# A change to a kernel

A Trainium2 kernel in raw Bass. Each change is traced through the code before it is run; then its result is given, and at the end why.

## The inputs

From the reference program:

~~~python
kernel_name = 'mk_gps_d2_gnn_r16_7c58ec'
~~~

The reference program's inputs, by name, type and shape:

~~~text
x: float32 [6250, 256]
src: int32 [100000]
dst: int32 [100000]
edge_weight: float32 [100000]
L0_gnn_w1: float32 [256, 256]
L0_gnn_gamma1: float32 [256]
L0_gnn_beta1: float32 [256]
L0_gnn_w2: float32 [256, 256]
L0_gnn_eps_weight: float32 [1]
L0_gnn_gamma_h: float32 [256]
L0_gnn_beta_h: float32 [256]
L0_mix_Wq: float32 [4, 256, 256]
L0_mix_Wk: float32 [4, 256, 256]
L0_mix_Wv: float32 [4, 256, 256]
L0_mix_Wo: float32 [4, 256, 256]
L0_mix_bo: float32 [4, 256]
L0_mix_ln1_g: float32 [4, 256]
L0_mix_ln1_b: float32 [4, 256]
L0_mix_W1: float32 [4, 256, 1024]
L0_mix_b1: float32 [4, 1024]
L0_mix_W2: float32 [4, 1024, 256]
L0_mix_b2: float32 [4, 256]
L0_mix_ln2_g: float32 [4, 256]
L0_mix_ln2_b: float32 [4, 256]
L0_ffn_router_w: float32 [8, 256]
L0_ffn_w1: float32 [8, 256, 256]
L0_ffn_b1: float32 [8, 256]
L0_ffn_w2: float32 [8, 256, 256]
L0_ffn_b2: float32 [8, 256]
L1_gnn_W_layer: float32 [256, 256]
L1_gnn_b_layer: float32 [256]
L1_gnn_w_a1: float32 [1, 256]
L1_gnn_b_a1: float32 [1]
L1_gnn_w_a2: float32 [1, 256]
L1_gnn_b_a2: float32 [1]
L1_mix_ln1_g: float32 [256]
L1_mix_ln1_b: float32 [256]
L1_mix_Wx: float32 [256, 256]
L1_mix_bx: float32 [256]
L1_mix_Wq: float32 [32, 4]
L1_mix_Wk: float32 [32, 4]
L1_mix_Wv: float32 [32, 32]
L1_mix_Wo: float32 [256, 256]
L1_mix_bo: float32 [256]
L1_mix_ln2_g: float32 [256]
L1_mix_ln2_b: float32 [256]
L1_mix_W1: float32 [256, 1024]
L1_mix_b1: float32 [1024]
L1_mix_W2: float32 [1024, 256]
L1_mix_b2: float32 [256]
L1_ffn_attention_mask: float32 [8, 1, 1, 256]
L1_ffn_wr: float32 [256, 1]
L1_ffn_br: float32 [1]
L1_ffn_w1: float32 [256, 1024]
L1_ffn_b1: float32 [1024]
L1_ffn_w2: float32 [1024, 256]
L1_ffn_b2: float32 [256]
~~~

## The kernel

This version passes the check below. Parts that the changes do not touch are left out, as marked.

~~~python
from contextlib import ExitStack, contextmanager
import numpy as np
import concourse.bass as bass
from concourse import mybir
F32 = mybir.dt.float32
I32 = mybir.dt.int32
BF16 = mybir.dt.bfloat16
ALU = mybir.AluOpType
ACT = mybir.ActivationFunctionType
AX_X = mybir.AxisListType.X
ds = bass.ds
P = 128
N = 6250
D = 256
# ... lines 15 to 18 left out
NCH = N // CW
# ... lines 20 to 29 left out
class Phase:
# ... lines 31 to 36 left out
    def sb(self, name, shape, dt=F32):
        return self.ctx.enter_context(self.nc.sbuf_tensor(f"{self.name}_{name}", shape, dt))
    def ps(self, name, shape, dt=F32):
        return self.ctx.enter_context(self.nc.psum_tensor(f"{self.name}_{name}", shape, dt))
    def sem(self, name):
        s = self.nc.alloc_semaphore(f"{self.name}_{name}")
        self.sems.append(s)
        return s
# ... lines 45 to 114 left out
HB = NODES // P
PB = 4
NB = 110
# ... lines 118 to 122 left out
class Edges:
    def __init__(self, nc, scratch, keep, sums, orders, table_d):
        def sb(ctx, name, shape, dt=F32):
            return ctx.enter_context(nc.sbuf_tensor(f"edges_{name}", shape, dt))
        self.nc, self.orders, self.table_d = nc, orders, table_d
        self.place = [None, sb(keep, "place1", [P, ET], I32)]
        self.record = [None, sb(keep, "record1", [P, ET, 3])]
        self.acc, self.bucket = sb(sums, "acc", [P, HB, D + 1]), sb(scratch, "bucket", [1, NPR], I32)
        self.rec, self.idx = sb(scratch, "rec", [P, ST, 3]), sb(scratch, "idx", [P, ST], I32)
        self.one = [sb(scratch, f"one{b}", [P, 2 * PB, P]) for b in range(2)]
# ... lines 133 to 140 left out
        sem = lambda name: nc.alloc_semaphore(f"edges_{name}")
# ... lines 142 to 144 left out
        self.landed = [sem(f"landed{q}") for q in range(GR)]
        self.scaled, self.onehot, self.summed, self.added = (sem(n) for n in ("scaled", "onehot", "summed", "added"))
    def dve_rank(self, dve, v):
        vec, mask, run = self.nc.vector, self.mask, self.run
# ... lines 149 to 166 left out
    def dve_place(self, dve):
        vec, rank_i = self.nc.vector, self.place[1]
# ... lines 169 to 220 left out
    def dve_select(self, dve, n):
# ... lines 222 to 225 left out
        T8 = 2 * PB
        self.nc.vector.tensor_tensor(self.one[n % 2][:, :, :], self.iota_t[:, None, :].to_broadcast([P, T8, P]),
                                     self.rec[:, n * T8:(n + 1) * T8, 0:1].to_broadcast([P, T8, P]), ALU.is_equal).then_inc(self.onehot, 1)
    def dve_add(self, dve, u, s_ps):
        h = dve.value_load(self.bucket[0:1, u:u + 1], min_val=0, max_val=HB - 1)
        dve.wait_ge(self.summed, u + 1)
        if u:
            dve.wait_ge(self.added, u)
        self.nc.vector.tensor_tensor(self.acc[:, ds(h, 1), :], self.acc[:, ds(h, 1), :], s_ps[u % 2][:, None, 0:D + 1], ALU.add).then_inc(self.added, 1)
# ... lines 235 to 242 left out
    def pe_sum(self, pe, u, s_ps):
        n, k = u // PB, u % PB
        if k == 0:
            pe.wait_ge(self.onehot, n + 1)
            pe.wait_ge(self.scaled, n + 1)
        if u >= 2:
            pe.wait_ge(self.added, u - 1)
        for t in range(2):
            mm = self.nc.tensor.matmul(s_ps[u % 2][:, 0:D + 1], self.one[n % 2][:, 2 * k + t, :], self.g[n % GR][:, 2 * k + t, :], start=(t == 0), stop=(t == 1))
        mm.then_inc(self.summed, 1)
def open_stage(nc, name, x_d, table_d, keys, weights, orders, edges, c_d):
    S = range(2)
    with Phase(nc, name) as ph:
# ... lines 256 to 262 left out
        ident, eps_t = ph.sb("ident", [P, P]), ph.sb("eps", [P, 1])
# ... lines 264 to 272 left out
        above, less = ([ph.sb(f"{n}{s}", [P, w]) for s in S] for n, w in (("above", HB + 1), ("less", HB)))
# ... lines 274 to 281 left out
        split, counted, summed, laid = ([ph.sem(f"{n}{s}") for s in S] for n in ("split", "counted", "summed", "laid"))
        masked, scanned, picked, placed, signed = ph.sem("masked"), ph.sem("scanned"), ph.sem("picked"), ph.sem("placed"), ph.sem("signed")
# ... lines 284 to 492 left out
    def __init__(self, nc, ph, x, ident, turned_ps, gain, offset, eps=1e-5, by_exp=False, depth=2, read=None):
        self.depth, self.read = depth, read
        self.nc, self.x, self.ident, self.ps, self.gain, self.offset, self.by_exp, self.eps = nc, x, ident, turned_ps, gain, offset, by_exp, eps
# ... lines 496 to 555 left out
def attend_rows(nc, name, span, edges, first, x_d, qT_d, mixer, c_d, gain_d, offset_d, wq_d, wk_d, wv_d, wo_d, bo_d):
    KH, KP, R, scale = 2, P, 32, 32 ** -0.25
    NQ = D // R
    with SpanPhase(nc, name, span) as ph:
        x = [ph.sb(f"x{b}", [TT, 2, D]) for b in range(2)]
        ident, blocks, eighth, bo, diag = ph.sb("ident", [P, P]), ph.sb("blocks", [KP, KH, P]), ph.sb("eighth", [P, P]), ph.sb("bo", [P, 2]), ph.sb("diag", [P, 2, P])
# ... lines 562 to 565 left out
        kmax, run, nbias, fade, ksum = ([ph.sb(f"{n}{b}", [KP, KH]) for b in range(2)] for n in ("kmax", "run", "nbias", "fade", "ksum"))
# ... lines 567 to 573 left out
        s_ps = [ph.ps(f"s_ps{k}", [P, 512]) for k in range(2)]
# ... lines 575 to 679 left out
        def _(act):
# ... lines 681 to 686 left out
            for c in range(NCH):
# ... lines 688 to 697 left out
                last.then_inc(faded, 1)
# ... lines 699 to 702 left out
                nc.scalar.activation(qe[b][:], qs[b][:], ACT.Exp, scale=scale).then_inc(q_exp, 1)
                if c + 2 < NCH:
                    ln.act_root(act, c + 2, b)
                if c:
                    act.wait_ge(qT_made, c - 1 + NOW)
                    act.wait_ge(q_saved[1 - b], (c - 1) // 2 * 16 + 16)
                    nc.scalar.activation(qT[1 - b][:, :, :], qTps, ACT.Copy).then_inc(qT_copied, 1)
                act.wait_ge(ekT_made, c + NOW)
                act.wait_ge(sum_made, c + OLD)
                nc.scalar.activation(ekT[b][:, :, :], ekps, ACT.Copy).then_inc(ekT_copied, 1)
# ... lines 713 to 716 left out
            nc.scalar.activation(qT[(NCH - 1) % 2][:, :, :], qTps, ACT.Copy).then_inc(qT_copied, 1)
# ... lines 718 to 723 left out
            nc.scalar.activation(mixer[:, :, :], ekT_ps[:, :].rearrange("p (h e) -> p h e", h=2), ACT.Copy).then_inc(kept, 1)
            act.wait_ge(kept, 1)
        @block.vector
        def _(dve):
# ... lines 728 to 740 left out
            def added(c, k):
# ... lines 742 to 750 left out
            for c in range(NCH):
# ... lines 752 to 754 left out
                nc.vector.tensor_reduce(kmax[b][:, :], kps, AX_X, ALU.max).then_inc(k_maxed, 1)
                dve.wait_ge(k_maxed, c + NOW)
                dve.wait_ge(k_run, c + PREV)
                dve.wait_ge(faded, c + PREV)
# ... lines 759 to 761 left out
                nc.vector.tensor_scalar(nbias[b][:, :], run[b][:, :], -scale, None, ALU.mult).then_inc(k_bias, 1)
# ... lines 763 to 765 left out
                nc.vector.tensor_reduce(qmax[b][:, :], qps, AX_X, ALU.max).then_inc(q_maxed, 1)
                dve.wait_ge(q_maxed, c + NOW)
                dve.wait_ge(q_exp, c + OLD)
                nc.vector.tensor_tensor(qs[b][:], qps, qmax[b][:, :].unsqueeze(2).to_broadcast([TT, 2 * NQ, R]), ALU.subtract).then_inc(q_less, 1)
# ... lines 770 to 777 left out
                nc.vector.tensor_reduce(qsum[b][:, :], qe[b][:], AX_X, ALU.add).then_inc(q_summed, 1)
# ... lines 779 to 783 left out
                nc.vector.tensor_tensor(qn[b][:], qe[b][:], qrec[b][:, :].unsqueeze(2).to_broadcast([TT, 2 * NQ, R]), ALU.mult).then_inc(q_normed, 1)
                added(c, 2)
                dve.wait_ge(faded, c + NOW)
# ... lines 787 to 800 left out
            nc.vector.tensor_tensor(sumt[:, :, :], sumt[:, :, :], rtotal[:, :].unsqueeze(2).to_broadcast([KP, KH, D]), ALU.mult).then_inc(ended, 1)
            dve.wait_ge(folded, 1)
            nc.vector.tensor_tensor(ctxT[:, :, :], k_ps[:, 0:KH * P].rearrange("p (h d) -> p h d", h=KH), blocks[:, :, :], ALU.mult).then_inc(masked, 1)
def forward_rows(nc, name, span, edges, first, rank, KH, KP, x_d, qT_d, mixer, out_d, c_d, gain_d, offset_d, w1_d, b1_d, w2_d, b2_d):
    F = 4 * D
    FG = F // P
    with (SpanPhase(nc, name, span) if span else Phase(nc, name)) as ph:
# ... lines 808 to 813 left out
        ident, ones, diag, b2row = ph.sb("ident", [P, P]), ph.sb("ones", [P, TT]), ph.sb("diag", [P, 2, P]), ph.sb("b2row", [TT, D])
# ... lines 815 to 817 left out
        s_ps = [ph.ps(f"s_ps{k}", [P, 512]) for k in range(2)]
# ... lines 819 to 830 left out
        def _(sp):
            for b in range(2):
                sp.sem_inc(saved[b], 16)
            def load(c, b):
                sp.dma_start(q[b][:, :, :], qT_d[:, :, ds(c * CW, CW)]).then_inc(loaded[b], 16)
# ... lines 836 to 915 left out
        def _(dve):
# ... lines 917 to 924 left out
            def plus_bias(c, b):
                dve.wait_ge(y_added, c + OLD)
                nc.vector.tensor_tensor(xb[b][:, :, :], x[b][:, :, :], b2row[:, None, :].to_broadcast([TT, 2, D]), ALU.add).then_inc(b2_added, 1)
            def added(c, k):
# ... lines 929 to 964 left out
def attend_low(nc, name, span, x_d, qT_d, mixer, c_d, gain_d, offset_d, wx_d, bx_d, wq_d, wk_d, wv_d, wo_d, bo_d):
    KP, R, NQ = 32, 4, 8
    with SpanPhase(nc, name, span) as ph:
        x = [ph.sb(f"x{b}", [TT, 2, D]) for b in range(3)]
        ident, blocks, eighth, diag = ph.sb("ident", [P, P]), ph.sb("blocks", [KP, D]), ph.sb("eighth", [P, KP]), ph.sb("diag", [P, 2, P])
# ... lines 970 to 975 left out
        kmax, run, nbias, fade, ksum = ([ph.sb(f"{n}{b}", [KP, 1]) for b in range(2)] for n in ("kmax", "run", "nbias", "fade", "ksum"))
# ... lines 977 to 986 left out
        (k_made, q_made, ekT_made, sum_made, qT_made, k_maxed, k_run, k_bias, q_plus, q_maxed, q_less, q_exp, q_summed, q_rec, q_normed, k_exp, faded,
         ekT_copied, qT_copied, sum_added, total_added) = (ph.loop_sem(n) for n in (
             "k_made", "q_made", "ekT_made", "sum_made", "qT_made", "k_maxed", "k_run", "k_bias", "q_plus", "q_maxed", "q_less", "q_exp", "q_summed",
             "q_rec", "q_normed", "k_exp", "faded", "ekT_copied", "qT_copied", "sum_added", "total_added"))
        started, ended, turned, scaled, fed_made, fed_plus, ctx_made, masked, ctx_turned, ctx_copied, mixed, kept = (ph.sem(n) for n in (
            "started", "ended", "turned", "scaled", "fed_made", "fed_plus", "ctx_made", "masked", "ctx_turned", "ctx_copied", "mixed", "kept"))
        ln = RowNorm(nc, ph, x, ident, turn_ps, gain, offset, by_exp=True, depth=3, read=sum_made)
# ... lines 994 to 1000 left out
        def _(sp):
# ... lines 1002 to 1008 left out
            def save(c):
                sp.wait_ge(qT_copied, c + NOW)
                sp.dma_start(qT_d[:, :, ds(c * CW, CW)], qT[c % 2][:, :, :]).then_inc(q_saved[c % 2], 16)
# ... lines 1012 to 1096 left out
        def _(act):
# ... lines 1098 to 1101 left out
            nc.scalar.activation(wxT[:, :, :], k_ps[:, :].rearrange("p (k f) -> p k f", k=2), ACT.Copy).then_inc(prepared, 1)
            act.wait_ge(prep, 2)
            nc.scalar.activation(fold[:, :, :], q_ps[:, 0:2 * P].rearrange("p (i j) -> p i j", i=2)[:, :, 0:2 * KP], ACT.Copy).then_inc(folded, 1)
            nc.scalar.activation(bq[:, :], q_ps[0:TT, 2 * P:2 * P + KP], ACT.Copy).then_inc(folded, 1)
# ... lines 1106 to 1108 left out
            for c in range(NCH):
# ... lines 1110 to 1113 left out
                nc.scalar.activation(ek[b][:, :], kps, ACT.Exp, bias=nbias[b][:, 0:1], accum_out=ksum[b][:, 0:1]).then_inc(k_exp, 1)
                act.wait_ge(sum_added, c + OLD)
                nc.scalar.activation(fade[b][:, :], run[1 - b][:, :], ACT.Exp, bias=nbias[b][:, 0:1]).then_inc(faded, 1)
# ... lines 1117 to 1120 left out
                nc.scalar.activation(qe[b][:], qs[b][:], ACT.Exp).then_inc(q_exp, 1)
                if c + 2 < NCH:
                    ln.act_root(act, c + 2, b)
                if c:
                    act.wait_ge(qT_made, c - 1 + NOW)
                    act.wait_ge(q_saved[1 - b], (c - 1) // 2 * 16 + 16)
                    nc.scalar.activation(qT[1 - b][:, 0, :], qTps, ACT.Copy).then_inc(qT_copied, 1)
                act.wait_ge(ekT_made, c + NOW)
                act.wait_ge(sum_made, c + OLD)
                nc.scalar.activation(ekT[b][:, :, :], ekps, ACT.Copy).then_inc(ekT_copied, 1)
            act.wait_ge(qT_made, NCH - 1 + NOW)
            act.wait_ge(q_saved[(NCH - 1) % 2], (NCH - 1) // 2 * 16 + 16)
            nc.scalar.activation(qT[(NCH - 1) % 2][:, 0, :], qTps, ACT.Copy).then_inc(qT_copied, 1)
            act.wait_ge(turned, 1)
            for k in range(2):
                last = nc.scalar.activation(means[:, k, :], k_ps[:, k * P:k * P + KP], ACT.Identity, bias=offset[:, k:k + 1], scale=gain[:, k:k + 1])
# ... lines 1137 to 1142 left out
            nc.scalar.activation(ctxT[:, :, :], k_ps[:, 0:2 * P].rearrange("p (k d) -> p k d", k=2)[:, :, 0:KP], ACT.Copy).then_inc(ctx_copied, 1)
            act.wait_ge(mixed, 1)
            nc.scalar.activation(mixer[0:KP, 0, :], ekT_ps[0:KP, 0:D], ACT.Copy).then_inc(kept, 1)
            act.wait_ge(kept, 1)
        @block.vector
        def _(dve):
# ... lines 1149 to 1167 left out
            def sums_added(c, b):
                dve.wait_ge(sum_made, c + NOW)
                dve.wait_ge(sum_added, c + PREV)
                nc.vector.scalar_tensor_tensor(sumt[:, :], sumt[:, :], fade[b][:, 0:1], sums, ALU.mult, ALU.add).then_inc(sum_added, 1)
            dve.wait_ge(started, 7)
            dve.wait_ge(folded, 2)
            for c in range(NCH):
# ... lines 1175 to 1177 left out
                nc.vector.tensor_reduce(kmax[b][:, :], kps, AX_X, ALU.max).then_inc(k_maxed, 1)
                dve.wait_ge(k_maxed, c + NOW)
                dve.wait_ge(k_run, c + PREV)
                dve.wait_ge(faded, c + PREV)
# ... lines 1182 to 1187 left out
                nc.vector.tensor_tensor(qb[b][:].rearrange("p (t g) r -> p t (g r)", t=2), q_ps[0:TT, 0:2 * KP].rearrange("p (t j) -> p t j", t=2),
                                        bq[:, None, :].to_broadcast([TT, 2, KP]), ALU.add).then_inc(q_plus, 1)
                dve.wait_ge(q_plus, c + NOW)
                nc.vector.tensor_reduce(qmax[b][:, :], qb[b][:], AX_X, ALU.max).then_inc(q_maxed, 1)
# ... lines 1192 to 1196 left out
                nc.vector.tensor_tensor(qs[b][:], qb[b][:], qmax[b][:, :].unsqueeze(2).to_broadcast([TT, 2 * NQ, R]), ALU.subtract).then_inc(q_less, 1)
# ... lines 1198 to 1201 left out
                nc.vector.tensor_reduce(qsum[b][:, :], qe[b][:], AX_X, ALU.add).then_inc(q_summed, 1)
# ... lines 1203 to 1205 left out
                dve.wait_ge(faded, c + NOW)
                dve.wait_ge(total_added, c + PREV)
                nc.vector.scalar_tensor_tensor(total[:, :], total[:, :], fade[b][:, 0:1], ksum[b][:, :], ALU.mult, ALU.add).then_inc(total_added, 1)
                dve.wait_ge(q_rec, c + NOW)
                dve.wait_ge(qT_made, c + OLD)
                nc.vector.tensor_tensor(qn[b][:], qe[b][:], qrec[b][:, :].unsqueeze(2).to_broadcast([TT, 2 * NQ, R]), ALU.mult).then_inc(q_normed, 1)
# ... lines 1212 to 1223 left out
GR = 5
EARLY_ROWS = 13
def bucket_rows(nc, sp, order, rec, bucket, loaded):
    sp.dma_start(rec[:, 0:ST, :], order[0].rearrange("(p t) c -> p t c", p=P)).then_inc(loaded, 16)
# ... lines 1228 to 1234 stand in the diff
            return ctx.enter_context(nc.sbuf_tensor(f"messages_{name}", shape, dt))
        self.nc, self.order, self.table_d = nc, order, table_d
        self.acc, self.ident, self.bucket = sb("acc", [P, HB, D + 1], ctx=held), sb("ident", [P, P], ctx=held), sb("bucket", [1, NPR], I32)
# ... lines 1238 to 1244 stand in the diff
        self.heldT = [sb(f"heldT{b}", [P, T8, P], BF16) for b in range(2)]
        self.stays, self.a1_c, self.look = sb("stays", [P, NPR]), sb("a1_c", [P, NPR]), sb("look", [P, NPR, LOOK], BF16)
# ... lines 1247 to 1266 stand in the diff
        pool.dma_start(self.bucket[0:1, :], order[1].rearrange("(o u) -> o u", o=1)).then_inc(self.loaded, 16)
        pool.wait_ge(self.loaded, 32)
        nc.gpsimd.tensor_copy(self.idx[:, :], self.rec[:, :, 1]).then_inc(self.ready, 1)
# ... lines 1270 to 1281 stand in the diff
        if n == 0:
            dve.wait_ge(self.ready, 2)
        if n >= ONES:
# ... lines 1285 to 1301 stand in the diff
        vec, b = self.nc.vector, n % 2
        now, new = slice(n * PB, (n + 1) * PB), slice(n * PB + 1, (n + 1) * PB + 1)
        dve.wait_ge(self.peaked, 2 * n + 2)
        if n:
            dve.wait_ge(self.raw, n)
        vec.tensor_tensor_scan(self.best[:, new], self.stays[:, now], self.peak[b][:, :], self.best[:, n * PB:n * PB + 1], ALU.mult, ALU.max).then_inc(self.chained, 1)
# ... lines 1308 to 1310 left out
        vec.tensor_tensor(self.mraw[b][:, :], self.best[:, new], self.a1_c[:, now], ALU.add).then_inc(self.raw, 1)
# ... lines 1312 to 1314 left out
        vec.scalar_tensor_tensor(self.m32[b][:, :], self.mraw[b][:, :], 0.01, self.mraw[b][:, :], ALU.mult, ALU.max).then_inc(self.maxed, 1)
        dve.wait_ge(self.maxed, n + 1)
        vec.tensor_copy(self.look[:, now, 3], self.m32[b][:, :]).then_inc(self.m_hi, 1)
        dve.wait_ge(self.m_hi, n + 1)
        vec.tensor_tensor(self.look[:, now, 4], self.m32[b][:, :], self.look[:, now, 3], ALU.subtract).then_inc(self.m_mid, 1)
        dve.wait_ge(self.m_mid, n + 1)
        vec.tensor_tensor(self.m[:, new], self.look[:, now, 3], self.look[:, now, 4], ALU.add).then_inc(self.m_sum, 1)
        dve.wait_ge(self.m_sum, n + 1)
        if n >= 2:
            dve.wait_ge(self.fallen, n - 1)
        vec.tensor_tensor(self.drop[b][:, :], self.m[:, now], self.m[:, new], ALU.subtract).then_inc(self.dropped, 1)
    def dve_exponents(self, dve, n):
        if not 0 <= n < NB:
            return
        vec, b = self.nc.vector, n % 2
# ... lines 1330 to 1340 stand in the diff
        if n >= 2:
            dve.wait_ge(self.exped, n - 1)
        vec.tensor_tensor(self.d[b][:, :], self.lz[b][:, :], self.found[b][:, :, 1], ALU.subtract).then_inc(self.less, 1)
    def dve_weight(self, dve, n):
        if not 0 <= n < NB:
            return
# ... lines 1347 to 1353 stand in the diff
        u = n * PB + k
        h = dve.value_load(self.bucket[0:1, u:u + 1], min_val=0, max_val=HB - 1)
        if k == 0:
            dve.wait_ge(self.faded, n + 1)
# ... lines 1358 to 1364 stand in the diff
            return
        act.wait_ge(self.onehot, n + 1)
        act.wait_ge(self.shifted, n + 1)
        if n:
            act.wait_ge(self.hturned, 2 * n)
        for j in range(T8):
            ins = self.nc.scalar.activation(self.held[:, j, :], self.one[n % ONES][:, j, :], ACT.Copy, scale=self.a2s[n % 2][:, j:j + 1])
        ins.then_inc(self.held_s, 1)
    def act_sign(self, act, n, k):
        if not 0 <= n < NB:
            return
# ... lines 1376 to 1382 stand in the diff
        b = n % 2
        act.wait_ge(self.dropped, n + 1)
        if n >= 2:
# ... lines 1386 to 1430 stand in the diff
        ones = ph.sb("ones", [1, P])
        a1_rows, a2_rows, a1_t = ph.sb("a1_rows", [HB, P]), ph.sb("a2_rows", [NT, TT]), ph.sb("a1_t", [P, NPR])
        bucket_row, bucket_f, is_bucket = ph.sb("bucket_row", [P, NPR], I32), ph.sb("bucket_f", [P, NPR]), ph.sb("is_bucket", [HB, NPR])
        rest, low, least, number, spare = ph.sb("rest", [P, NPR]), ph.sb("low", [NT, 1]), ph.sb("least", [1, 1]), ph.sb("number", [P, 1]), ph.sb("spare", [P, P])
        p_ps, t_ps = ph.ps("p_ps", [P, 512]), ph.ps("t_ps", [P, 512])
        loaded, edge0, pre, found0 = (ph.sem(n) for n in ("loaded", "edge0", "pre", "found0"))
        ident, iota_t, look, shift, stays = ms.ident, ms.iota_t, ms.look, ms.shift, ms.stays
# ... lines 1438 to 1440 left out
        def _(sp):
            sp.wait_ge(edge0, 1)
            for to, src in ((iota_t[:, :], c_d["iota"]), (ident[:, :], c_d["ident"]), (a1_rows[0:HB - 1, :], scores_d[1, 0:FULL].rearrange("(h l) -> h l", l=P)),
                            (a1_rows[HB - 1:HB, 0:N - FULL], scores_d[1, FULL:N].rearrange("(o l) -> o l", o=1)),
                            (a2_rows[:, :], scores_d[0].rearrange("(t p) -> t p", p=TT)), (bucket_row[:, :], ms.order[1].partition_broadcast(P))):
# ... lines 1446 to 1460 left out
        def _(dve):
            nc.vector.memset(a1_rows[:, :], 0.0).then_inc(edge0, 1)
            nc.vector.memset(ones[:, :], 1.0).then_inc(edge0, 1)
            nc.vector.memset(ms.best[:, 0:1], 0.0).then_inc(edge0, 1)
            nc.vector.memset(ms.m[:, 0:1], 0.0).then_inc(edge0, 1)
            nc.vector.memset(stays[:, 0:1], 0.0).then_inc(edge0, 1)
            nc.vector.memset(look[:, :, 5:6], 0.0).then_inc(edge0, 1)
            nc.vector.memset(ms.acc[:, :, :], 0.0).then_inc(edge0, 1)
# ... lines 1469 to 1472 left out
            step(nc.vector.tensor_reduce(low[:, :], a2_rows[:, :], AX_X, ALU.min))
            dve.wait_ge(found0, 1)
            step(nc.vector.tensor_reduce(least[:, :], p_ps[0:1, 0:NT], AX_X, ALU.min))
            step(nc.vector.tensor_tensor_reduce(spare[:, :], ident[:, :], iota_t[:, :], 1.0, 0.0, ALU.mult, ALU.add, number[:, :]))
            dve.wait_ge(found0, 2)
            step(nc.vector.tensor_scalar(shift[:, 0:1], p_ps[:, 64:65], -1.0, 1.0, ALU.mult, ALU.add))
            step(nc.vector.tensor_scalar(shift[:, 1:2], p_ps[:, 64:65], -1.0, None, ALU.add))
# ... lines 1480 to 1485 left out
            step(nc.vector.tensor_scalar(ms.a1_c[:, :], a1_t[:, :], shift[:, 1:2], None, ALU.add))
            step(nc.vector.tensor_copy(look[:, :, 0], a1_t[:, :]))
            dve.wait_ge(pre, 11)
            step(nc.vector.tensor_tensor(rest[:, :], a1_t[:, :], look[:, :, 0], ALU.subtract))
            dve.wait_ge(pre, 12)
            step(nc.vector.tensor_copy(look[:, :, 1], rest[:, :]))
            dve.wait_ge(pre, 13)
            step(nc.vector.tensor_tensor(look[:, :, 2], rest[:, :], look[:, :, 1], ALU.subtract))
            dve.wait_ge(pre, 14)
            dve.wait_ge(edge0, 7)
def forward_messages(nc, name, span, ms, KH, KP, x_d, qT_d, mixer, out_d, c_d, gain_d, offset_d, w1_d, b1_d, w2_d, b2_d):
    F = 4 * D
    FG = F // P
    STEPS = 4
    with SpanPhase(nc, name, span) as ph:
# ... lines 1501 to 1505 left out
        ident, ones, diag, b2row = ms.ident, ph.sb("ones", [P, TT]), ph.sb("diag", [P, 2, P]), ph.sb("b2row", [TT, D])
        gain, offset, b2, b1 = ph.sb("gain", [P, 2]), ph.sb("offset", [P, 2]), ph.sb("b2", [P, 2]), ph.sb("b1", [P, FG])
        w1, w2 = ph.sb("w1", [P, 2, F]), ph.sb("w2", [P, FG, D])
        a_ps, y_ps = ph.ps("a_ps", [P, 512]), ph.ps("y_ps", [P, 512])
        f_ps = [ph.ps(f"f_ps{i}", [P, 512]) for i in range(2)]
        ms.banks(ph)
# ... lines 1512 to 1522 left out
        def _(sp):
            def load(c, b):
                sp.dma_start(q[b][:, :, :], qT_d[:, :, ds(c * CW, CW)]).then_inc(loaded[b], 16)
# ... lines 1526 to 1539 left out
        def _(pe):
# ... lines 1541 to 1546 left out
                    for k in range(KH):
                        mm = nc.tensor.matmul(aps[:, t, :], q[b][:, k, t * TT:(t + 1) * TT], mixer[0:KP, k, :], start=(k == 0), stop=(k == KH - 1))
                mm.then_inc(a_made, 1)
# ... lines 1550 to 1562 stand in the diff
                mm = nc.tensor.matmul(y_ps[0:TT, k * P:(k + 1) * P], ones[:, :], diag[:, k, :], start=True, stop=True)
            mm.then_inc(b2_made, 1)
            pe.wait_ge(weights, 16 * len(loads))
# ... lines 1566 to 1568 left out
            for c in range(NCH):
                b, s = c % 2, STEPS * c - 2
# ... lines 1571 to 1596 left out
                step(s + 2, next_attention, lambda: lower_part(0, 0))
                step(s + 3, lambda: lower_part(0, 1), lambda: lower_part(1, 0))
                if c + 1 < NCH:
# ... lines 1600 to 1606 stand in the diff
            act.preload_act_table_set("natural_log_exp_and_others")
            act.wait_ge(ln.eps_ready, 1)
            act.wait_ge(weights, 16 * len(loads))
            ln.act_root(act, 0, 0)
            ln.act_affine(act, 0, 0, up_done)
            def step(s, first, second, reload=False):
                ms.act_sign(act, s + 1, 0)
                first()
                ms.act_sign(act, s + 1, 1)
                ms.act_held(act, s + 2)
                second()
                if reload:
# ... lines 1619 to 1624 stand in the diff
                    if m == 0 and c:
                        act.wait_ge(y_made, c + PREV)
                    act.wait_ge(up, 4 * c + m + 1)
# ... lines 1628 to 1635 left out
                        ln.act_affine(act, c + 1, 1 - b, up_done)
                step(s, lambda: curve(0), lambda: curve(1), reload=True)
                step(s + 1, lambda: curve(2), lambda: curve(3), reload=True)
# ... lines 1639 to 1645 stand in the diff
            def attention(c, b):
                dve.wait_ge(loaded[b], c // 2 * 32 + 32)
                dve.wait_ge(a_made, c + NOW)
# ... lines 1649 to 1653 left out
            def plus_bias(c, b):
                dve.wait_ge(y_added, c + OLD)
                if c >= 2:
                    dve.wait_ge(saved[b], c // 2 * 16)
                nc.vector.tensor_tensor(y[b][:, :, :], x[b][:, :, :], b2row[:, None, :].to_broadcast([TT, 2, D]), ALU.add).then_inc(b2_added, 1)
            def step(s, first, second):
# ... lines 1660 to 1674 stand in the diff
            dve.wait_ge(weights, 16 * len(loads))
            for k in range(2):
                nc.vector.tensor_scalar(diag[:, k, :], ident[:, :], b2[:, k:k + 1], None, ALU.mult).then_inc(prep, 1)
# ... lines 1678 to 1682 left out
            for c in range(NCH):
                b, s = c % 2, STEPS * c - 2
# ... lines 1685 to 1699 left out
                    nc.vector.tensor_tensor(y[c % 2][:, :, :], yps, y[c % 2][:, :, :], ALU.add).then_inc(y_added, 1)
                step(s, last_output, lambda: None)
                step(s + 1, lambda: None, lambda: None)
# ... lines 1703 to 1709 stand in the diff
    def __init__(self, ph, x_d, xn_d, mix_d, c_d, router_d, w1_d, w2_d, b1_d, b2_d):
        NE, E2 = 8, self.SHOWN
        self.x = [ph.sb(f"x{b}", [P, 2, CW]) for b in range(3)]
        self.xn, self.mix = ([ph.sb(f"{n}{b}", [TT, 2, D]) for b in range(3)] for n in ("xn", "mix"))
        self.ident, self.router, self.before = ph.sb("ident", [P, P]), ph.sb("router", [P, 2, NE]), ph.sb("before", [TT, NE, NE])
# ... lines 1715 to 1731 left out
def message_layer(nc, name, ahead, edges, xn_d, u_d, norm_d, factors, c_d, eps_d, w1_d, w2_d, g1_d, o1_d, g2_d, o2_d, spread):
# ... lines 1733 to 1742 left out
    with Phase(nc, name) as ph:
        acc = edges.acc
        ident, w1, w2, epsw, eps_t = ph.sb("ident", [P, P]), ph.sb("w1", [P, 2, D]), ph.sb("w2", [P, 2, D]), ph.sb("epsw", [P, 1]), ph.sb("eps", [P, 1])
# ... lines 1746 to 1753 left out
        o_ps, m_ps = ([ph.ps(f"{n}{b}", [P, 512]) for b in range(3)] for n in ("o_ps", "m_ps"))
        d_ps = ph.ps("d_ps", [P, 512])
# ... lines 1756 to 1828 left out
        def _(act):
# ... lines 1830 to 1834 left out
            def keep_y(g):
                act.wait_ge(turned, g + 1)
                after(act, z_made, g - 2)
                nc.scalar.activation(y[g % 3][:, :, 0:width[g]], o_ps[g % 3][:, :].rearrange("p (k c) -> p k c", k=2)[:, :, 0:width[g]],
                                     ACT.Copy).then_inc(y_kept, 1)
            keep_y(0)
            for g in range(NG):
# ... lines 1842 to 1844 left out
                nc.scalar.activation(z[:, :, g * GW:g * GW + width[g]], m_ps[g % 3][:, :].rearrange("p (h c) -> p h c", h=2)[:, :, 0:width[g]],
                                     ACT.Copy).then_inc(z_kept, 1)
# ... lines 1847 to 1851 left out
            for c in range(NCH):
                after(act, u_made, c - 2)
                for h in range(2):
                    ins = nc.scalar.activation(y[c % 3][:, h, 0:CW], z[:, h, c * CW:(c + 1) * CW], ACT.Relu, bias=shift1[:, h:h + 1], scale=scale1[:, h:h + 1])
# ... lines 1856 to 1858 left out
        def _(dve):
            def join(g):
# ... lines 1861 to 1863 left out
                nc.vector.scalar_tensor_tensor(yr[g % 3][0:lanes, 0:tiles, :], xn[g % 3][0:lanes, 0:tiles, :], epsw[0:lanes, 0:1],
                                               acc[0:lanes, 2 * g:2 * g + tiles, 0:D], ALU.mult, ALU.add).then_inc(joined, 1)
# ... lines 1866 to 1869 left out
            def factors_of(k, statted, gain, offset, scale, shift):
# ... lines 1871 to 1878 left out
                nc.vector.tensor_tensor(scale, inv[:, :], gain[:, :], ALU.mult).then_inc(sem, 1)
                dve.wait_ge(sem, 3)
                nc.vector.tensor_tensor(t[:, :], mv[:, :, 0], scale, ALU.mult).then_inc(sem, 1)
                dve.wait_ge(sem, 4)
                nc.vector.tensor_tensor(shift, offset[:, :], t[:, :], ALU.subtract).then_inc(sem, 1)
                dve.wait_ge(sem, 5)
            nc.vector.memset(eps_t[:, :], 1e-5).then_inc(eps_set, 1)
            nc.vector.tensor_scalar(deg[:, :], acc[:, :, D], 1.0, None, ALU.max).then_inc(counted, 1)
# ... lines 1887 to 1898 left out
            for c in range(NCH):
                dve.wait_ge(u_made, c + 1)
                nc.vector.tensor_tensor(z[:, :, c * CW:(c + 1) * CW], m_ps[c % 3][:, :].rearrange("p (h c) -> p h c", h=2)[:, :, 0:CW],
                                        norm_row[:, None, c * CW:(c + 1) * CW].to_broadcast([P, 2, CW]), ALU.mult).then_inc(u_kept, 1)
# ... lines 1903 to 1905 left out
def experts_project(nc, name, ahead, u_d, factors, x2_d, rows_d, table_d, w1_d, w2_d, w_d, b_d, wa_d, ba_d, a_d, edges, spread):
# ... lines 1907 to 1913 left out
    with Phase(nc, name) as ph:
# ... lines 1915 to 1917 left out
        ident, router, before, b1, b2 = ahead.ident, ahead.router, ahead.before, ahead.b1, ahead.b2
# ... lines 1919 to 1925 left out
        acc = [ph.sb(f"acc{b}", [TT, 2, D]) for b in range(4)]
# ... lines 1927 to 1939 left out
        turn_ps, l_ps, r_ps = ph.ps("turn_ps", [P, 512]), ph.ps("l_ps", [P, 512]), ph.ps("r_ps", [P, 512])
        f_ps, y_ps = [ph.ps(f"f_ps{b}", [P, 512]) for b in range(3)], [ph.ps(f"y_ps{b}", [P, 512]) for b in range(2)]
# ... lines 1942 to 1949 left out
        l_made, l_read, less, exped, route, comb_ready, comb_turned, combT_copied = (ph.sem(n) for n in (
            "l_made", "l_read", "less", "exped", "route", "comb_ready", "comb_turned", "combT_copied"))
        up, gelu, y_made, y_read = (ph.sem(n) for n in ("up", "gelu", "y_made", "y_read"))
        statted1, aggred1, rooted1, inverted1, normed1, n1_turned, n1_copied, made, added, scored = (ph.sem(n) for n in (
# ... lines 1954 to 1967 left out
        def _(sp):
# ... lines 1969 to 1981 left out
            for c in range(NCH + 2):
                if 3 <= c + 3 < NCH:
                    load(c + 3)
                if 0 <= c - 2 < NCH:
                    sp.wait_ge(added, 2 * (c - 2) + 2)
                    sp.dma_start(rows_of(table_d, c - 2), row[c % 2][:, :, 0:D + 2]).then_inc(h_saved[c % 2], 16)
# ... lines 1988 to 1990 left out
                if c < NCH:
                    sp.wait_ge(y_read, SLOTS_OF * (c + 1))
                    sp.dma_start(rows_of(x2_d, c), acc[c % 4][:, :, :]).then_inc(x2_saved[c % 4], 16)
# ... lines 1994 to 2003 left out
        def _(pe):
# ... lines 2005 to 2056 left out
            def fall(n):
# ... lines 2058 to 2109 left out
        def _(act):
# ... lines 2111 to 2118 left out
            def roots(c0, c1, c2):
# ... lines 2120 to 2125 left out
                if c1 is not None:
                    act.wait_ge(less, c1 + 1)
                    after(act, comb_ready, c1 - 1)
                    nc.scalar.activation(ex[c1 % 2][:, :, :], les[c1 % 2][:, :, :], ACT.Exp).then_inc(exped, 1)
                if c0 is not None:
                    act.wait_ge(rooted0, c0 + 1)
                    after(act, t_made, c0 - 1)
                    nc.scalar.activation(rstd0[c0 % 2][:, :], dev0[c0 % 2][:, :], ACT.Exp, scale=-0.5).then_inc(inverted0, 1)
                if c2 is not None:
                    act.wait_ge(rooted1, c2 + 1)
                    after(act, normed1, c2 - 1)
                    nc.scalar.activation(rstd1[c2 % 2][:, :], dev1[c2 % 2][:, :], ACT.Exp, scale=-0.5).then_inc(inverted1, 1)
            def keep_t(c):
# ... lines 2139 to 2142 left out
                nc.scalar.activation(tT[c % 2][:, :, :], feature_major(turn_ps), ACT.Copy).then_inc(t_copied, 1)
            def keep_comb(c):
# ... lines 2145 to 2147 left out
                nc.scalar.activation(combT[c % 2][:, :], l_ps[0:NE, 256:256 + CW], ACT.Copy).then_inc(combT_copied, 1)
            def keep_n1(c):
# ... lines 2150 to 2152 left out
                nc.scalar.activation(n1T[c % 2][:, :, :], feature_major(turn_ps), ACT.Copy).then_inc(n1_copied, 1)
# ... lines 2154 to 2185 left out
        def _(dve):
# ... lines 2187 to 2211 left out
            def rows0(c):
# ... lines 2213 to 2222 left out
                nc.vector.tensor_tensor(acc[c % 4][:, :, :], x1[c % 2][:, :, :], t[c % 2][:, :, :], ALU.add).then_inc(t_made, 1)
            def routing1(c):
# ... lines 2225 to 2230 left out
                nc.vector.tensor_tensor(les[c % 2][:, :, :], lg[:, :, :], lmax[:, :].unsqueeze(2).to_broadcast([TT, 2, NE]), ALU.subtract).then_inc(less, 1)
            def routing2(c):
                dve.wait_ge(exped, c + 1)
# ... lines 2234 to 2254 left out
                nc.vector.tensor_tensor(comb[c % 2][:], psel[:], pgr[:, :].unsqueeze(2).to_broadcast([TT, 2, NE]), ALU.mult).then_inc(comb_ready, 1)
            def begin(c):
# ... lines 2257 to 2259 left out
                nc.vector.tensor_tensor(acc[c % 4][:, :, :], acc[c % 4][:, :, :], yps[m % 2], ALU.add).then_inc(y_read, 1)
# ... lines 2261 to 2351 left out
def close_tokens(nc, name, ms, out_d, mix_d, add_d, c_d, wr_d, br_d, w1_d, b1_d, w2_d, b2_d):
# ... lines 2353 to 2366 left out
    with Phase(nc, name) as ph:
        acc, ident = ms.acc, ms.ident
# ... lines 2369 to 2377 left out
        dev, rstd, plus, shift, wraw = (ph.sb(n, [P, HB]) for n in ("dev", "rstd", "plus", "shift", "wraw"))
# ... lines 2379 to 2381 left out
        cand, less = [ph.sb(f"cand{b}", [P, 1], I32) for b in range(2)], [ph.sb(f"less{b}", [P, 1], I32) for b in range(2)]
# ... lines 2383 to 2387 left out
        rooted, inverted, shifted = (ph.sem(n) for n in ("rooted", "inverted", "shifted"))
# ... lines 2389 to 2423 left out
        def _(pe):
# ... lines 2425 to 2445 left out
            def fall(c, j, half):
# ... lines 2447 to 2584 left out
        def _(dve):
            def scale(n):
# ... lines 2587 to 2737 left out
def network(nc, a, out_d, parts=None):
# ... lines 2739 to 2744 left out
    orders = [[dram(f"sorted_{n}", [SLOTS, 3]), nc.dram_tensor(f"bucket_{n}", [NPR], I32).ap()] for n in ("dst", "src")]
# ... lines 2746 to 2789 left out
    held, later = ExitStack(), ExitStack()
    ms = Messages(nc, held, later, orders[1], h_rows)
# ... lines 2792 to 2871 left out
~~~

## The check

Each version is built for the chip and then run in the instruction-level simulator with its race detector on. The run must end, and the outputs must be finite and agree with the reference within bounds. A version can fail by a data race, a semaphore race, a deadlock, NaN or inf, wrong values, a read of memory that it has not written, or a refusal by the build. The simulator fills memory that was never written with NaN and refuses most reads of bytes that still belong to an earlier tile. The race detector takes semaphore waits and drains, with what follows from them, as order. Queue order serves between TensorE's matmuls and transposes, except in the row-tile case below; on another engine it does not order a compute instruction's write after an earlier compute instruction's read, whatever the distance. It also counts as data races, when nothing orders them, two engines on one PSUM bank and 32-partition quadrant, reads included; two matmuls from different row tiles of one tiling mode into one bank and quadrant; and two Pool instructions in which different Q7 cores both read or both write the same 16 partitions, the cores being counted from each operand's start partition. A wait on an engine's compute instruction covers its earlier compute instructions. Most reads of SBUF or PSUM bytes last written under another tensor's name are refused, padding included.

## Change 1, to the kernel above

~~~diff
--- before.py
+++ after.py
@@ -1228,7 +1228,11 @@
     sp.dma_start(bucket[0:1, :], order[1].rearrange("(o u) -> o u", o=1)).then_inc(loaded, 16)
 LOOK = 6
 T8 = 2 * PB
-HELD, ONES = 1, 4
+ONES = 5
+ROWS = 6
+LAG = 2
+FADES = 4
+LOOK_AT = 288
 class Messages:
     def __init__(self, nc, held, ctx, order, table_d):
         def sb(name, shape, dt=F32, ctx=ctx):
@@ -1238,7 +1242,7 @@
         self.lane, self.idx = sb("lane", [P, ST]), sb("idx", [P, ST], I32)
         with ExitStack() as early:
             self.rec = sb("rec", [P, ST, 3], ctx=early)
-        self.g = [sb(f"g{q}", [P, T8, D + 2]) for q in range(GR)]
+        self.g = [sb(f"g{q}", [P, T8, D + 2]) for q in range(ROWS)]
         self.iota_t = sb("iota", [P, P])
         self.one = [sb(f"one{b}", [P, T8, P]) for b in range(ONES)]
         self.held = sb("held", [P, T8, P])
@@ -1247,20 +1251,21 @@
         self.best, self.m, self.shift = sb("best", [P, NPR + 1]), sb("m", [P, NPR + 1]), sb("shift", [P, 2])
         self.a2s, self.peak, self.mraw, self.m32, self.drop, self.fall = ([sb(f"{n}{b}", [P, w]) for b in range(2)] for n, w in (
             ("a2s", T8), ("peak", PB), ("mraw", PB), ("m32", PB), ("drop", PB), ("fall", PB)))
-        self.fade = [sb(f"fade{b}", [P, PB]) for b in range(3)]
+        self.fade = [sb(f"fade{b}", [P, PB]) for b in range(FADES)]
         self.found, self.z, self.lz, self.d, self.ev = ([sb(f"{n}{b}", s) for b in range(2)] for n, s in (
             ("found", [P, T8, 2]), ("z", [P, T8]), ("lz", [P, T8]), ("d", [P, T8]), ("ev", [P, T8])))
         sem = lambda name: nc.alloc_semaphore(f"messages_{name}")
         self.loaded, self.ready = sem("loaded"), sem("ready")
-        self.landed = [sem(f"landed{q}") for q in range(GR)]
+        self.landed = [sem(f"landed{q}") for q in range(ROWS)]
         (self.onehot, self.shifted, self.held_s, self.hturned, self.signed, self.peaked, self.chained, self.raw, self.maxed, self.m_hi, self.m_mid,
          self.m_sum, self.dropped, self.fallen, self.faded, self.looked, self.read, self.zs, self.lzs, self.less, self.exped, self.weighted, self.summed,
-         self.added) = (sem(n) for n in (
+         self.added, self.weighed) = (sem(n) for n in (
              "onehot", "shifted", "held_s", "hturned", "signed", "peaked", "chained", "raw", "maxed", "m_hi", "m_mid",
-             "m_sum", "dropped", "fallen", "faded", "looked", "read", "zs", "lzs", "less", "exped", "weighted", "summed", "added"))
+             "m_sum", "dropped", "fallen", "faded", "looked", "read", "zs", "lzs", "less", "exped", "weighted", "summed", "added", "weighed"))
     def banks(self, ph):
-        self.hT_ps, self.look_ps = ph.ps("hT_ps", [P, 512]), ph.ps("look_ps", [P, 512])
+        self.hT_ps = [ph.ps(f"hT_ps{k}", [P, 512]) for k in range(2)]
         self.s_ps = [ph.ps(f"s_ps{k}", [P, 512]) for k in range(2)]
+        self.look_ps = [p[:, LOOK_AT:LOOK_AT + T8 * LOOK] for p in self.s_ps]
     def pool_prepare(self, pool):
         nc, order = self.nc, self.order
         pool.dma_start(self.rec[:, :, :], order[0].rearrange("(p t) c -> p t c", p=P)).then_inc(self.loaded, 16)
@@ -1270,12 +1275,12 @@
         nc.gpsimd.tensor_copy(self.lane[:, :], self.rec[:, :, 0]).then_inc(self.ready, 1)
         pool.wait_ge(self.ready, 2)
     def pool_gather(self, pool, n):
-        if n >= GR:
-            pool.wait_ge(self.summed, (n - GR + 1) * PB)
+        if n >= ROWS:
+            pool.wait_ge(self.summed, (n - ROWS + 1) * PB)
         for j in range(T8):
             t = n * T8 + j
-            self.nc.gpsimd.indirect_dma_start(self.g[n % GR][:, j, :], None, self.table_d, bass.IndirectOffsetOnAxis(self.idx[:, t:t + 1], 0)).then_inc(
-                self.landed[n % GR], 16)
+            self.nc.gpsimd.indirect_dma_start(self.g[n % ROWS][:, j, :], None, self.table_d, bass.IndirectOffsetOnAxis(self.idx[:, t:t + 1], 0)).then_inc(
+                self.landed[n % ROWS], 16)
     def dve_hold(self, dve, n):
         if not 0 <= n < NB:
             return
@@ -1285,17 +1290,17 @@
             dve.wait_ge(self.summed, (n - ONES + 1) * PB)
         self.nc.vector.tensor_tensor(self.one[n % ONES][:, :, :], self.iota_t[:, None, :].to_broadcast([P, T8, P]),
                                      self.lane[:, n * T8:(n + 1) * T8].unsqueeze(2).to_broadcast([P, T8, P]), ALU.is_equal).then_inc(self.onehot, 1)
-        dve.wait_ge(self.landed[n % GR], (n // GR + 1) * (16 * T8))
+        dve.wait_ge(self.landed[n % ROWS], (n // ROWS + 1) * (16 * T8))
         if n >= 2:
             dve.wait_ge(self.held_s, n - 1)
-        self.nc.vector.tensor_scalar(self.a2s[n % 2][:, :], self.g[n % GR][:, :, D + 1], self.shift[:, 0:1], 1.0, ALU.add, ALU.max).then_inc(self.shifted, 1)
+        self.nc.vector.tensor_scalar(self.a2s[n % 2][:, :], self.g[n % ROWS][:, :, D + 1], self.shift[:, 0:1], 1.0, ALU.add, ALU.max).then_inc(self.shifted, 1)
     def dve_peak(self, dve, n, k):
         if not 0 <= n < NB:
             return
         if n >= 2:
             dve.wait_ge(self.chained, n - 1)
-        dve.wait_ge(self.signed, 2 * n + k + 1)
-        self.nc.vector.tensor_reduce(self.peak[n % 2][:, 2 * k:2 * k + 2], self.hT_ps[:, :].rearrange("p (u e) -> p u e", u=2), AX_X, ALU.max).then_inc(self.peaked, 1)
+        dve.wait_ge(self.hturned, 2 * n + k + 1)
+        self.nc.vector.tensor_reduce(self.peak[n % 2][:, 2 * k:2 * k + 2], self.hT_ps[k][:, :].rearrange("p (u e) -> p u e", u=2), AX_X, ALU.max).then_inc(self.peaked, 1)
     def dve_chain(self, dve, n):
         if not 0 <= n < NB:
             return
@@ -1330,11 +1335,11 @@
         dve.wait_ge(self.looked, n + 1)
         if n >= 2:
             dve.wait_ge(self.less, n - 1)
-        vec.tensor_reduce(self.found[b][:, :, :], self.look_ps[:, 0:T8 * LOOK].rearrange("p (j k c) -> p j k c", k=2, c=3), AX_X, ALU.add).then_inc(self.read, 1)
+        vec.tensor_reduce(self.found[b][:, :, :], self.look_ps[n % 2].rearrange("p (j k c) -> p j k c", k=2, c=3), AX_X, ALU.add).then_inc(self.read, 1)
         dve.wait_ge(self.read, n + 1)
         if n >= 2:
             dve.wait_ge(self.lzs, n - 1)
-        vec.tensor_tensor(self.z[b][:, :], self.found[b][:, :, 0], self.g[n % GR][:, :, D + 1], ALU.add).then_inc(self.zs, 1)
+        vec.tensor_tensor(self.z[b][:, :], self.found[b][:, :, 0], self.g[n % ROWS][:, :, D + 1], ALU.add).then_inc(self.zs, 1)
         dve.wait_ge(self.zs, n + 1)
         vec.scalar_tensor_tensor(self.lz[b][:, :], self.z[b][:, :], 0.01, self.z[b][:, :], ALU.mult, ALU.max).then_inc(self.lzs, 1)
         dve.wait_ge(self.lzs, n + 1)
@@ -1347,7 +1352,7 @@
         one = self.one[n % ONES]
         dve.wait_ge(self.held_s, n + 1)
         dve.wait_ge(self.exped, n + 1)
-        self.nc.vector.tensor_tensor(one[:, :, :], one[:, :, :], self.ev[n % 2][:, :].unsqueeze(2).to_broadcast([P, T8, P]), ALU.mult).then_inc(self.weighted, 1)
+        self.nc.vector.tensor_tensor(one[:, 0:PB, :], one[:, 0:PB, :], self.ev[n % 2][:, 0:PB].unsqueeze(2).to_broadcast([P, PB, P]), ALU.mult).then_inc(self.weighted, 1)
     def dve_add(self, dve, n, k):
         if not 0 <= n < NB:
             return
@@ -1358,7 +1363,7 @@
         dve.wait_ge(self.summed, u + 1)
         if u:
             dve.wait_ge(self.added, u)
-        self.nc.vector.scalar_tensor_tensor(self.acc[:, ds(h, 1), :], self.acc[:, ds(h, 1), :], self.fade[n % 3][:, k:k + 1], self.s_ps[u % 2][:, None, 0:D + 1],
+        self.nc.vector.scalar_tensor_tensor(self.acc[:, ds(h, 1), :], self.acc[:, ds(h, 1), :], self.fade[n % FADES][:, k:k + 1], self.s_ps[u % 2][:, None, 0:D + 1],
                                             ALU.mult, ALU.add).then_inc(self.added, 1)
     def act_held(self, act, n):
         if not 0 <= n < NB:
@@ -1376,7 +1381,7 @@
         if n >= 2:
             act.wait_ge(self.looked, n - 1)
         act.wait_ge(self.hturned, 2 * n + k + 1)
-        self.nc.scalar.activation(self.heldT[n % 2][:, k * PB:(k + 1) * PB, :], self.hT_ps[:, :].rearrange("p (j e) -> p j e", j=PB), ACT.Sign).then_inc(self.signed, 1)
+        self.nc.scalar.activation(self.heldT[n % 2][:, k * PB:(k + 1) * PB, :], self.hT_ps[k][:, :].rearrange("p (j e) -> p j e", j=PB), ACT.Sign).then_inc(self.signed, 1)
     def act_fade(self, act, n):
         if not 0 <= n < NB:
             return
@@ -1386,45 +1391,56 @@
             act.wait_ge(self.faded, n - 1)
         self.nc.scalar.activation(self.fall[b][:, :], self.drop[b][:, :], ACT.Relu, scale=-1.0).then_inc(self.fallen, 1)
         act.wait_ge(self.fallen, n + 1)
-        if n >= 3:
-            act.wait_ge(self.added, (n - 2) * PB)
-        self.nc.scalar.activation(self.fade[n % 3][:, :], self.fall[b][:, :], ACT.Exp, scale=-1.0).then_inc(self.faded, 1)
+        if n >= FADES:
+            act.wait_ge(self.added, (n - FADES + 1) * PB)
+        self.nc.scalar.activation(self.fade[n % FADES][:, :], self.fall[b][:, :], ACT.Exp, scale=-1.0).then_inc(self.faded, 1)
     def act_exp(self, act, n):
         if not 0 <= n < NB:
             return
         act.wait_ge(self.less, n + 1)
         if n >= 2:
             act.wait_ge(self.weighted, n - 1)
+            act.wait_ge(self.weighed, n - 1)
         self.nc.scalar.activation(self.ev[n % 2][:, :], self.d[n % 2][:, :], ACT.Exp).then_inc(self.exped, 1)
+    def act_weight(self, act, n):
+        if not 0 <= n < NB:
+            return
+        one = self.one[n % ONES]
+        act.wait_ge(self.exped, n + 1)
+        for j in range(PB, T8):
+            ins = self.nc.scalar.activation(one[:, j, :], one[:, j, :], ACT.Copy, scale=self.ev[n % 2][:, j:j + 1])
+        ins.then_inc(self.weighed, 1)
     def pe_turn(self, pe, n, k):
         if not 0 <= n < NB:
             return
         if k == 0:
             pe.wait_ge(self.held_s, n + 1)
-        if n or k:
-            pe.wait_ge(self.peaked, 2 * n + k)
+        if n:
+            pe.wait_ge(self.peaked, 2 * n + k - 1)
+            pe.wait_ge(self.signed, 2 * n + k - 1)
         for j in range(PB):
-            mm = self.nc.tensor.transpose(self.hT_ps[:, j * P:(j + 1) * P], self.held[:, k * PB + j, :], self.ident[:, :])
+            mm = self.nc.tensor.transpose(self.hT_ps[k][:, j * P:(j + 1) * P], self.held[:, k * PB + j, :], self.ident[:, :])
         mm.then_inc(self.hturned, 1)
     def pe_look(self, pe, n):
         if not 0 <= n < NB:
             return
         pe.wait_ge(self.m_mid, n + 1)
         pe.wait_ge(self.signed, 2 * n + 2)
-        if n:
-            pe.wait_ge(self.read, n)
+        if n >= 2:
+            pe.wait_ge(self.read, n - 1)
         for j in range(T8):
-            mm = self.nc.tensor.matmul(self.look_ps[:, j * LOOK:(j + 1) * LOOK], self.heldT[n % 2][:, j, :], self.look[:, n * PB + j // 2, :], start=True, stop=True)
+            mm = self.nc.tensor.matmul(self.look_ps[n % 2][:, j * LOOK:(j + 1) * LOOK], self.heldT[n % 2][:, j, :], self.look[:, n * PB + j // 2, :], start=True, stop=True)
         mm.then_inc(self.looked, 1)
     def pe_sum(self, pe, n, k):
         if not 0 <= n < NB:
             return
         u = n * PB + k
         pe.wait_ge(self.weighted, n + 1)
+        pe.wait_ge(self.weighed, n + 1)
         if u >= 2:
             pe.wait_ge(self.added, u - 1)
         for t in range(2):
-            mm = self.nc.tensor.matmul(self.s_ps[u % 2][:, 0:D + 1], self.one[n % ONES][:, 2 * k + t, :], self.g[n % GR][:, 2 * k + t, 0:D + 1], start=(t == 0), stop=(t == 1))
+            mm = self.nc.tensor.matmul(self.s_ps[u % 2][:, 0:D + 1], self.one[n % ONES][:, 2 * k + t, :], self.g[n % ROWS][:, 2 * k + t, 0:D + 1], start=(t == 0), stop=(t == 1))
         mm.then_inc(self.summed, 1)
 def prepare_messages(nc, name, span, ms, scores_d, c_d):
     with SpanPhase(nc, name, span) as ph:
@@ -1550,13 +1566,13 @@
             def step(s, first, second):
                 ms.pe_turn(pe, s + 1, 0)
                 first()
-                ms.pe_sum(pe, s - 1, 0)
-                ms.pe_sum(pe, s - 1, 1)
+                ms.pe_sum(pe, s - LAG, 0)
+                ms.pe_sum(pe, s - LAG, 1)
                 ms.pe_turn(pe, s + 1, 1)
                 second()
                 ms.pe_look(pe, s)
-                ms.pe_sum(pe, s - 1, 2)
-                ms.pe_sum(pe, s - 1, 3)
+                ms.pe_sum(pe, s - LAG, 2)
+                ms.pe_sum(pe, s - LAG, 3)
             attention(0, 0)
             pe.wait_ge(prep, 3)
             for k in range(2):
@@ -1600,7 +1616,7 @@
                     pe.wait_ge(a_added, c + 1 + NOW)
                     ln.pe_turn(pe, c + 1, 1 - b)
                 lower_part(1, 1)
-            for s in range(STEPS * NCH - 2, NB + 1):
+            for s in range(STEPS * NCH - 2, NB + LAG):
                 step(s, lambda: None, lambda: None)
         @block.scalar
         def _(act):
@@ -1619,6 +1635,7 @@
                     act.preload_act_table_set("natural_log_exp_and_others")
                 ms.act_fade(act, s + 1)
                 ms.act_exp(act, s)
+                ms.act_weight(act, s)
             for c in range(NCH):
                 b, s = c % 2, STEPS * c - 2
                 def curve(m):
@@ -1639,7 +1656,7 @@
                 step(s + 2, lambda: None, root)
                 step(s + 3, lambda: None, lambda: None)
                 affine()
-            for s in range(STEPS * NCH - 2, NB + 1):
+            for s in range(STEPS * NCH - 2, NB + LAG):
                 step(s, lambda: None, lambda: None)
         @block.vector
         def _(dve):
@@ -1660,15 +1677,15 @@
                 ms.dve_hold(dve, s + 2)
                 ms.dve_peak(dve, s + 1, 0)
                 first()
-                ms.dve_add(dve, s - 1, 0)
-                ms.dve_add(dve, s - 1, 1)
+                ms.dve_add(dve, s - LAG, 0)
+                ms.dve_add(dve, s - LAG, 1)
                 ms.dve_peak(dve, s + 1, 1)
                 ms.dve_chain(dve, s + 1)
                 second()
                 ms.dve_exponents(dve, s)
-                ms.dve_add(dve, s - 1, 2)
+                ms.dve_add(dve, s - LAG, 2)
                 ms.dve_weight(dve, s)
-                ms.dve_add(dve, s - 1, 3)
+                ms.dve_add(dve, s - LAG, 3)
             ln.dve_start(dve)
             nc.vector.memset(ones[:, :], 1.0).then_inc(prep, 1)
             attention(0, 0)
@@ -1703,7 +1720,7 @@
                 step(s + 2, next_rows, lambda: None)
                 step(s + 3, next_norm, next_bias)
             finish(NCH - 1)
-            for s in range(STEPS * NCH - 2, NB + 1):
+            for s in range(STEPS * NCH - 2, NB + LAG):
                 step(s, lambda: None, lambda: None)
 class Ahead:
     SHOWN = 2
~~~

### Trace

1. The hunks in order.
- Constants: `HELD` goes, `ONES` 4→5, and `ROWS` = 6, `LAG` = 2, `FADES` = 4, `LOOK_AT` = 288 are new.
- `g` and `landed`: 5→6 slots. `fade`: 3→4. New semaphore `weighed`.
- `banks`: `hT_ps` becomes two banks. `look_ps` becomes columns 288..335 of each `s_ps` bank.
- `pool_gather`, `dve_hold`: modulus and waits go over to `ROWS`.
- `dve_peak`: waits on `hturned` instead of `signed` and reads `hT_ps[k]`.
- `dve_exponents`: reads `look_ps[n % 2]`.
- `dve_weight`: scales tiles 0..3 only. The new `act_weight` scales tiles 4..7.
- `dve_add`, `act_fade`: fade slots modulo 4.
- `act_sign`: reads `hT_ps[k]`.
- `act_exp`: also waits on `weighed`.
- `pe_turn`: waits on both `peaked` and `signed`, one block back. `pe_look`: waits `read >= n - 1`. `pe_sum`: waits on `weighed`.
- Steps: sums and adds lag by 2, and the tails run to `NB + LAG`.

2. PSUM room. Before: `hT_ps`, `look_ps`, two `s_ps`, `a_ps`, `y_ps`, two `f_ps`, which is 8 banks. After: two `hT_ps`, two `s_ps`, and the same four, which is again 8. Columns 288..335 end below 512 and begin above D + 1 = 257, so bytes are disjoint. SBUF grows by 8·258·4 = 8256 bytes for `g`, 4096 for `one` and 16 for `fade`. The total cannot be formed from the printed lines.

3. `hT_ps[k]` for n = 0, k = 0. PE runs four transposes into bank `hT_ps[0]`, and the last does `then_inc(self.hturned, 1)`, giving 1.
- ACT in `act_sign(0, 0)`: `act.wait_ge(self.hturned, 2 * n + k + 1)`, that is 1, then it reads all 512 columns of `hT_ps[0]` on 128 partitions.
- DVE in `dve_peak(0, 0)`: `dve.wait_ge(self.hturned, 2 * n + k + 1)`, also 1, then it reads all of `hT_ps[0]` too.
Does anything order the two reads? The removed line `dve.wait_ge(self.signed, 2 * n + k + 1)` did so: the reduction began after the Sign read had finished. Nothing replaces it. The remaining DVE wait is `chained >= n - 1`, DVE's own. On the ACT side, `looked >= n - 1` is a PE count; no wait on `peaked` is present. Both engines are released by the same increment.

4. Are two reads a conflict? The Trainium skill's PSUM page states that ScalarE and VectorE reads of one bank × quadrant at once raise `PSUM_COLLISION`, reads against reads included. The check counts the pair as a data race. The same bank and all four quadrants are involved here.

5. Middle trip, n = 50, k = 1: both wait for `hturned >= 102` and read `hT_ps[1]`. ACT's other wait is `looked >= 49`. PE's waits before transpose 102 are `peaked >= 100` and `signed >= 100`, which cover block 49 only. Neither engine's read in block 50 is ordered with the other's. The last block, n = 109, has `hturned >= 219` and 220 in the same way. The race stands in every block.

6. Does `pe_turn` protect the rewrite of the bank? For (n, k) it needs (n−1, k) read: that is count 2(n−1)+k+1 = 2n+k−1 on both semaphores, which matches both lines. The write after the reads is ordered.

7. The `look_ps` bank shared with `s_ps`. Take a tail step with empty lambdas and even s. PE issues `pe_sum(s - 2, 0)` into bank 0 and `pe_sum(s - 2, 1)`, whose wait is `added >= 4(s-2)`. Then come `pe_turn(s + 1, 1)` with `peaked >= 2s + 2`, and `pe_look(s)` into bank s % 2 = 0. DVE's `dve_add(s - 2, 0)` reads bank 0 and makes `added` 4(s−2)+1. `pe_look(s)` waits for `m_mid >= s + 1` and `signed` 2s+2, and `pe_turn` before it for `peaked` 2s+2; `m_mid` and `peaked` are produced from the chain and peaks of block s in DVE step s − 1, `signed` by `act_sign(s, 1)` in ACT step s − 1, and `read >= s - 1` comes from step s − 2. None covers the add of step s. A PE write can therefore meet a DVE read in one bank: a second race.

8. The reverse direction: after `pe_look(s)` PE issues `pe_sum(s - 2, 2)` into bank 0 with `added >= 4(s-2)+1`, while `dve_exponents(s)` reads `look_ps[s % 2]` after `looked`. No wait on `read >= s + 1` stands before that sum, so for even s this is unordered also. As for accumulation bits, each two-matmul sum group is issued without a look matmul between its halves, so a `start=True` of the look clears nothing still needed.

9. `act_weight` writes `one[:, 4:8, :]` in place. Its earlier ACT reader `act_held(n)` is covered by `exped >= n + 1`, since the Exp is a later ACT instruction. `dve_weight` touches tiles 0..3 only, and `pe_sum` waits on both halves. `ev` reuse is covered by `weighted` and `weighed` at n − 1. This closes.

10. Slot reuse. `dve_hold(s + 2)` waits `summed >= 4(s-2)`, which is blocks through s − 3, done in PE step s − 1. `act_fade(s + 1)` waits `added >= 4(s-2)`, also done in step s − 1. Gather n waits for block n − 6, the last user of its slot. Could the steps lock each other? `pe_look(s)` needs `read` s − 1, produced in DVE step s − 2, and `dve_add(s - 2, 2)` follows `dve_exponents(s)`, which needs only that look. No cycle appears in the printed lines.

11. New operands: ACT Copy with a `[P, 1]` scale on SBUF, and DVE reading one PSUM tensor. Both are legal. Uses of `ms.g` or `GR` in left-out lines cannot be judged.

12. Weighing. The build, space and deadlock checks show no fault in what is printed. The first fault met is the unordered pair `act_sign`/`dve_peak` on `hT_ps[0]` in block 0, released by one increment on every schedule. The shared look/sum banks add a second race. The forecast is a data race, as a PSUM bank conflict.

Verdict before the run: it fails with a data race (chance of passing: 3 in 100).

### Result

The version failed with a data race.

~~~text
PsumBankConflict: PSUM bank conflict (core 0): Activation READ(forward1_hT_ps0) and the earlier DVE READ(forward1_hT_ps0) both use PSUM bank 4, partitions 0-31, and nothing orders them: the earlier instruction is DVE instruction #5940 and engine Activation is only synchronized with DVE instructions through #5937.
Prior Instruction I-68809 : DVE TensorReduce wait:S[messages_hturned]>=1 out=[dt.float32@messages_peak0_set:[[4, 128], [1, 2]]] in=[dt.float32@forward1_hT_ps0_set:[[512, 128], [256, 2], [1, 256]]] op=AluOpType.max axis=AxisListType.X  update:S[messages_peaked]++1
Current Instruction I-64671 : ACT Activation wait:S[messages_hturned]>=1 out=[dt.bfloat16@messages_heldT0_set:[[1024, 128], [1, 512]]] in=[dt.float32@forward1_hT_ps0_set:[[512, 128], [1, 512]], 0, 1, 0] func=ActivationFunctionType.Sign  update:S[messages_signed]++1
~~~

## Trying a fix

Step 3 found this fault: #5940 is the DVE `TensorReduce` of `dve_peak`, unordered with the Activation `Sign` read; ACT knows DVE only through #5937. Restoring the `signed` wait supplies the order. Steps 7 and 8 name the same slip on the shared `s_ps` banks, mended too.

~~~diff
--- before.py
+++ after.py
@@ -1300,5 +1300,5 @@
         if n >= 2:
             dve.wait_ge(self.chained, n - 1)
-        dve.wait_ge(self.hturned, 2 * n + k + 1)
+        dve.wait_ge(self.signed, 2 * n + k + 1)
         self.nc.vector.tensor_reduce(self.peak[n % 2][:, 2 * k:2 * k + 2], self.hT_ps[k][:, :].rearrange("p (u e) -> p u e", u=2), AX_X, ALU.max).then_inc(self.peaked, 1)
     def dve_chain(self, dve, n):
@@ -1429,4 +1429,5 @@
         if n >= 2:
             pe.wait_ge(self.read, n - 1)
+            pe.wait_ge(self.added, (n - 2) * PB + n % 2 + 1)
         for j in range(T8):
             mm = self.nc.tensor.matmul(self.look_ps[n % 2][:, j * LOOK:(j + 1) * LOOK], self.heldT[n % 2][:, j, :], self.look[:, n * PB + j // 2, :], start=True, stop=True)
@@ -1438,4 +1439,5 @@
         pe.wait_ge(self.weighted, n + 1)
         pe.wait_ge(self.weighed, n + 1)
+        pe.wait_ge(self.read, min(n + 2 + (k >= 2 + n % 2), NB))
         if u >= 2:
             pe.wait_ge(self.added, u - 1)
~~~

`signed` puts each peak after its Sign read. The look now follows the add that reads its bank, and later sums follow the look's read; `n + 2` also covers block 1's look before the first sums. Each awaited DVE event depends only on PE work already issued in the printed order, and no space changes. The main risk is a cycle through left-out `curve` or `up` lines, or a fault elsewhere that the early stop hid. Chance of passing: 84 in 100.

The patched version passed the check.

The run confirms that `signed` separates the two readers and that all added waits build and end without deadlock; the patched version was not run on a chip. It cures the conflict, giving up the overlap of Sign and peak reads within one `hT_ps` bank. The `added` and `read` hunks were not tested alone. Their order is real; for `n >= 1` the `read` waits at `k = 0` and `k = 1` repeat order that the `added` waits already imply. The forecast's cycle risk rested on left-out lines. Its clause that each awaited DVE event depends only on PE work was too short: those events also wait on ACT counts such as `signed` and `faded`, and on the gathers.

## Why change 1 failed

The rule that decides the case is on the Trainium skill's PSUM page: ScalarE and VectorE may not use one bank and quadrant at once, even when both only read. Before the change the two readers shared a bank as well, but the `signed` wait started the reduction after Sign had finished. A chip can be harmed too when the reads overlap: for streams that overlap, that page reports this pair raising the error in 20 of 20 executes, with colliding readers mostly getting wrong data.

The trace in hindsight. Steps 3 and 4 decided it: one increment releases both readers, and two reads are enough for a conflict.

The first run stopped there, so the fault of steps 7 and 8 was never reported by itself; the printed waits support it. Steps 7 and 8 work out even s; for odd s the same holds in bank 1, with `dve_add(s - 2, 1)` and `pe_sum(s - 2, 3)`. With `signed` restored, the `signed` wait in `pe_turn` is implied by `peaked`. The passing run settles that the build finds room, which step 2 left open. Step 10 is wrong in one clause: `dve_exponents(s)` needs more than that look, since from block 2 on it also waits for `exped >= s - 1`, which ACT makes in step s - 2; the finding of no cycle is not changed by it.

To carry over. When a wait on another engine's semaphore is replaced, check whether it was the only thing keeping two engines' accesses to one PSUM bank and quadrant apart, reads included.
